# A change to a kernel

A Trainium2 kernel in raw Bass. Each change is traced through the code before it is run; then its result is given, and at the end why.

## The inputs

From the reference program:

~~~python
kernel_name = 'mk_conv_attn_hybrid_d4_conv_nchw512_r4_ca5826'
~~~

The reference program's inputs, by name, type and shape:

~~~text
x: float32 [4, 128, 16, 32]
L0_conv_w_qkv: float32 [128, 384]
L0_conv_b_qkv: float32 [384]
L0_conv_w_out: float32 [128, 128]
L0_conv_b_out: float32 [128]
L0_conv_gamma1: float32 [128]
L0_conv_beta1: float32 [128]
L0_conv_gamma2: float32 [128]
L0_conv_beta2: float32 [128]
L1_conv_Wq: float32 [192, 128]
L1_conv_Wk: float32 [192, 128]
L1_conv_Wv: float32 [128, 128]
L1_conv_Wout: float32 [128, 128]
L1_conv_bout: float32 [128]
L2_attn_in_proj_weight: float32 [384, 128]
L2_attn_in_proj_bias: float32 [384]
L2_attn_out_weight: float32 [128, 128]
L2_attn_out_bias: float32 [128]
L2_ffn_W1: float32 [512, 128]
L2_ffn_b1: float32 [512]
L2_ffn_W2: float32 [512, 512]
L2_ffn_b2: float32 [512]
L2_ffn_W3: float32 [128, 512]
L2_ffn_b3: float32 [128]
L3_attn_Wq: float32 [128, 128]
L3_attn_Wk: float32 [128, 128]
L3_attn_Wv: float32 [128, 128]
L3_attn_Wff1: float32 [128, 128]
L3_attn_bff1: float32 [128]
L3_attn_Wff2: float32 [128, 128]
L3_attn_bff2: float32 [128]
L3_ffn_gate_w: float32 [8, 128]
L3_ffn_base_w1: float32 [8, 256, 128]
L3_ffn_spline_w1: float32 [8, 256, 128, 8]
L3_ffn_scaler_w1: float32 [8, 256, 128]
L3_ffn_base_w2: float32 [8, 256, 128]
L3_ffn_spline_w2: float32 [8, 256, 128, 8]
L3_ffn_scaler_w2: float32 [8, 256, 128]
L3_ffn_base_w3: float32 [8, 128, 256]
L3_ffn_spline_w3: float32 [8, 128, 256, 8]
L3_ffn_scaler_w3: float32 [8, 128, 256]
~~~

## The kernel

This version passes the check below. Parts that the changes do not touch are left out, as marked.

~~~python
from contextlib import ExitStack
import numpy as np
import concourse.bass as bass
from concourse import mybir
F32 = mybir.dt.float32
BF16 = mybir.dt.bfloat16
F16 = mybir.dt.float16
ALU = mybir.AluOpType
ACT = mybir.ActivationFunctionType
AX = mybir.AxisListType
B = 4
C = 128
S = 512
P = 128
QT = S // P
HEADS = 8
DH = C // HEADS
VW = P + DH
HID = 512
KH = HID // P
NE = 8
FF = 256
NB = 8
NF = NB + 1
DIL = 4
WIN = 32
EMB = 64
STEPS = S - 1
# ... lines 29 to 38 stand in the diff
    def __init__(self, nc, stage):
        self.nc, self.stage, self.sem, self.per, self.n = nc, stage, {}, {}, {}
    def add(self, **per):
        for name, k in per.items():
            self.sem[name] = self.nc.alloc_semaphore(name=f"{self.stage}_{name}")
            self.per[name], self.n[name] = k, 0
    def up(self, ins, name, by=1):
        ins.then_inc(self.sem[name], by)
        self.n[name] += by
    def seq(self, eng, ins, name, i=None):
        self.up(ins, name)
        self.wait(eng, name, self.n[name], i)
    def wait(self, eng, name, n, i=None):
        if i is None:
            if n > 0:
                eng.wait_ge(self.sem[name], n)
        elif self.per[name]:
            eng.wait_ge(self.sem[name], i * self.per[name] + n)
    def check(self, *names):
        for name in names:
            assert self.n[name] == self.per[name], (name, self.n[name], self.per[name])
def layer_norm_pe(pe, sg, ones, src, sq, mean_ps, var_ps, k, i, src_sig, src_n):
    sg.wait(pe, src_sig, src_n, i)
    sg.up(pe.matmul(mean_ps, ones, src, start=True, stop=True), "ln_mean")
    sg.wait(pe, "ln_sq", k, i)
    sg.up(pe.matmul(var_ps, ones, sq, start=True, stop=True), "ln_var")
# ... lines 65 to 68 left out
    sg.up(act.activation(sd, var_ps, ACT.Sqrt, bias=eps), "ln_sd")
def layer_norm_dve(dve, sg, src, xc, sd, mean_ps, dst, k, i, gamma=None, beta=None):
    sg.wait(dve, "ln_mean", k, i)
    sg.seq(dve, dve.tensor_tensor(xc, src, mean_ps, ALU.subtract), "ln_cent", i)
# ... lines 73 to 79 left out
def global_attention(nc, t):
    UNITS = HEADS * QT
    with ExitStack() as ctx:
        def sb(name, shape, dt=F32):
            return ctx.enter_context(nc.sbuf_tensor(name, shape, dt))
        def ps(name):
            return ctx.enter_context(nc.psum_tensor(name, [P, S], F32))
        sg = Signals(nc, "global")
        sg.add(ga_loads=0, ga_loads_sp=0, x_load=16, gn_mm=2, dve_step=11, dve_gn=3, act_gn=1, gx=1, ln_mean=3, ln_var=3, ln_sq=3,
               ln_sd=3, ln_cent=3, ln_out=3, vones=0, x1_done=1, x2_done=1, ga_z=1)
        for l in (0, 1):
            sg.add(**{f"q_ps{l}": 1, f"k_ps{l}": 1, f"v_ps{l}": 1, f"q_done{l}": 1, f"k_done{l}": 1, f"v_done{l}": 1,
# ... lines 92 to 103 left out
        cols = sb("cols0", [P, 8])
        bvrow, onerow = sb("bvrow", [1, C]), sb("onerow", [1, P])
        w1 = {n: sb(n, [P, C]) for n in ("w1q", "w1k", "w1v", "w1o")}
# ... lines 107 to 111 left out
        col = lambda ap: ap.rearrange("(p o) -> p o", o=1)
        loads = [(t.ident[:], a["c_ident"]), (t.ones[:], a["c_ones"]), (t.hmask[:], a["c_hmask"]), (t.eps[:], a["c_eps"]),
# ... lines 114 to 128 left out
        def _(sp):
            for dst, src in loads[0::2]:
                sg.up(sp.dma_start(dst, src), "ga_loads_sp", 16)
            with sp.Fori(0, B) as i:
                sg.wait(sp, "x1_done", 0, i)
# ... lines 134 to 185 left out
        def attention_act(act, l, i):
# ... lines 187 to 197 left out
            def copy(u):
                h, j = u // QT, u % QT
                sg.wait(act, f"ptrans{l}", u + 1, i)
                if h >= 2:
                    sg.wait(act, f"pv{l}", h - 1, i)
# ... lines 203 to 210 left out
        def attention_dve(dve, l, i):
# ... lines 212 to 216 left out
            sg.wait(dve, f"v_ps{l}", 1, i)
# ... lines 218 to 237 left out
            sg.wait(dve, f"pv{l}", HEADS, i)
# ... lines 239 to 306 left out
def batch_attention(nc, t):
    with ExitStack() as ctx:
        def sb(name, shape, dt=F32):
            return ctx.enter_context(nc.sbuf_tensor(name, shape, dt))
        def ps(name):
            return ctx.enter_context(nc.psum_tensor(name, [P, S], F32))
        sg = Signals(nc, "batch")
        sg.add(ba_loads=0, zs_done=1, qkv_ps=B, qkv_done=B, ba_step=4 * B + 6, ba_shift=1, ba_exp=1, attn_done=B, ot_ps=1,
               ot_done=1, proj_ps=1, x3_done=1)
# ... lines 316 to 326 left out
        loads = [(w[:], a["bw_in"]), (wo[:], a["bw_out"]), (brow[:], a["L2_attn_in_proj_bias"].rearrange("(o n) -> o n", o=1)),
# ... lines 328 to 334 left out
        def _(pe):
            sg.wait(pe, "ba_loads", 16 * len(loads))
            with pe.Fori(0, QT) as i:
                sg.wait(pe, "zs_done", 1, i)
                for b in range(B):
# ... lines 340 to 342 left out
                    sg.up(pe.matmul(pq[b % 2][:, 0:3 * C], one[:], brow[:], start=False, stop=True), "qkv_ps")
# ... lines 344 to 350 left out
        def _(act):
            with act.Fori(0, QT) as i:
                for b in range(B):
                    sg.wait(act, "qkv_ps", b + 1, i)
                    sg.up(act.activation(qkv[:, b, :], pq[b % 2][:, 0:3 * C], ACT.Copy), "qkv_done")
                sg.wait(act, "ba_shift", 1, i)
                sg.up(act.activation(sc[:], sc[:], ACT.Exp, scale=DH ** -0.5), "ba_exp")
                sg.wait(act, "ot_ps", 1, i)
                sg.up(act.activation(oT[:].rearrange("p b n -> p (b n)"), pt[:], ACT.Copy), "ot_done")
        @block.vector
        def _(dve):
            with dve.Fori(0, QT) as i:
# ... lines 363 to 365 left out
                keys, values = qkv[:, :, C:2 * C], qkv[:, :, 2 * C:3 * C]
                cube = prod[:].rearrange("p (b c) -> p b c", b=B)
                for b in range(B):
                    query = qkv[:, b:b + 1, 0:C].to_broadcast([P, B, C])
                    sg.seq(dve, dve.tensor_tensor(cube, query, keys, ALU.mult), "ba_step", i)
                    sg.seq(dve, dve.tensor_reduce(sc[:, b].rearrange("p k h -> p (k h)"),
                                                  prod[:].rearrange("p (g d) -> p g d", d=DH), AX.X, ALU.add), "ba_step", i)
                bykey = sc[:].rearrange("p b k h -> p b h k")
                sg.seq(dve, dve.tensor_reduce(mx[:], bykey, AX.X, ALU.max), "ba_step", i)
                for b in range(B):
                    ins = dve.tensor_tensor(sc[:, b], sc[:, b], mx[:, b:b + 1, :].to_broadcast([P, B, HEADS]), ALU.subtract)
# ... lines 377 to 380 left out
                sg.seq(dve, dve.tensor_reduce(rs[:], bykey, AX.X, ALU.add), "ba_step", i)
                sg.seq(dve, dve.reciprocal(rs[:], rs[:]), "ba_step", i)
                for b in range(B):
# ... lines 384 to 386 left out
                                                  ALU.mult), "ba_step", i)
                    sg.seq(dve, dve.tensor_reduce(o[:, b, :], prod[:].rearrange("p (k c) -> p c k", k=B), AX.X, ALU.add), "ba_step", i)
                    ob = o[:, b, :].rearrange("p (h d) -> p h d", d=DH)
                    sg.seq(dve, dve.tensor_tensor(ob, ob, rs[:, b, :].rearrange("p (h o) -> p h o", o=1).to_broadcast([P, HEADS, DH]),
                                                  ALU.mult), "attn_done", i)
                sg.wait(dve, "proj_ps", 1, i)
                sg.seq(dve, dve.scalar_tensor_tensor(out=tile(t.x3), in0=pp[:].rearrange("p (b n) -> p b n", b=B), scalar=bo[:, 0:1],
                                                     in1=tile(t.x2), op0=ALU.add, op1=ALU.add), "x3_done", i)
        for name in sg.per:
            if sg.per[name]:
# ... lines 397 to 430 stand in the diff
        H1, H2 = sb("H1", [P, KH, 2, B], F16), sb("H2", [P, KH, 2, B], F16)
# ... lines 432 to 496 stand in the diff
            sg.up(pe.matmul(py[:, 0:B], t.ones[:], t.x3[:, :, 0], start=True, stop=True), "y_mm")
            sg.wait(pe, "y_act", 1)
            sg.up(pe.matmul(py[:, 0:B], t.ones[:], ysq[:], start=True, stop=True), "y_mm")
# ... lines 500 to 506 stand in the diff
            for m in range(KH):
                ins = pe.matmul(pv[:, NV + m:NV + m + 1], w1[:, P * m:P * m + P], b3[:], start=True, stop=True)
            sg.up(ins, "v_ps")
            sg.wait(pe, "scales", 2)
# ... lines 511 to 579 stand in the diff
            sg.seq(dve, dve.tensor_tensor(yc[:], t.x3[:, :, 0], py[:, 0:B], ALU.subtract), "y_step")
            sg.wait(dve, "y_act", 2)
            sg.seq(dve, dve.reciprocal(ysd[:], ysd[:]), "y_step")
# ... lines 583 to 594 stand in the diff
            sg.wait(dve, "wm_ps", 1)
            sg.seq(dve, dve.tensor_reduce(wpow[:], py[0:2, 0:P], AX.X, ALU.max), "scales")
            sg.seq(dve, dve.tensor_scalar(wpow[:], wpow[:], WLOW, None, ALU.max), "scales")
            bits = lambda x: x.bitcast(mybir.dt.int32)
            sg.seq(dve, dve.tensor_scalar(bits(wpow[:]), bits(wpow[:]), 255 << 23, None, ALU.bitwise_and), "scales")
            sg.seq(dve, dve.tensor_scalar(bits(winv[:]), bits(wpow[:]), -1, 254 << 23, ALU.mult, ALU.add), "scales")
            for n, x in enumerate((wpow, winv)):
                sg.seq(dve, dve.tensor_scalar(wdiag[:, 2 * n:2 * n + 2], t.ident[0:2, 0:2], x[:, 0:1], None, ALU.mult), "scales")
            sg.wait(dve, "wm_ps", 2)
# ... lines 604 to 686 stand in the diff
                sg.seq(dve, dve.tensor_tensor_scan(Y[:, b, 1:S], ones1[:, 0:STEPS], slope[:, 0:STEPS, b], y0[:, b:b + 1],
                                                   ALU.mult, ALU.add), "states")
            sg.seq(dve, dve.tensor_tensor(t.x4[:], t.x3[:], Y[:], ALU.add), "states")
        for name in sg.per:
            if sg.per[name]:
                sg.check(name)
class ExpertBuffers:
    LOADS = 16 * 9
    def __init__(self, sb, name, scalers=None):
        self.first, self.second = sb(f"W12_{name}", [P, 2, NF, FF]), sb(f"W3_{name}", [P, 2, NF, C])
        self.scalers = scalers or (sb("s12", [P, 2, FF]), sb("s3", [P, 2, C]))
    def load(self, sp, dram, e, loaded):
        first, second, (s12, s3) = self.first, self.second, self.scalers
        pick = lambda n: dram[n][bass.ds(e, 1)].rearrange("o p x -> (o p) x")
        for w in range(2):
            sp.dma_start(first[:, w, 0:NB, :].rearrange("p c o -> p (c o)"), pick(f"spline{w + 1}")).then_inc(loaded, 16)
            sp.dma_start(first[:, w, NB, :], pick(f"base{w + 1}")).then_inc(loaded, 16)
            sp.dma_start(s12[:, w, :], pick(f"scaler{w + 1}")).then_inc(loaded, 16)
        sp.dma_start(second[:, :, 0:NB, :].rearrange("p k c o -> p k (c o)"), pick("spline3").rearrange("p (k x) -> p k x", k=2)).then_inc(loaded, 16)
        sp.dma_start(second[:, :, NB, :], pick("base3").rearrange("p (k x) -> p k x", k=2)).then_inc(loaded, 16)
        sp.dma_start(s3[:], pick("scaler3").rearrange("p (k x) -> p k x", k=2)).then_inc(loaded, 16)
    def scale(self, pool, k, scaled):
        first, second, (s12, s3) = self.first, self.second, self.scalers
        c, o = k // 2, k % 2
        pool.tensor_tensor(first[:, o, c, :], first[:, o, c, :], s12[:, o, :], ALU.mult)
        pool.tensor_tensor(second[:, o, c, :], second[:, o, c, :], s3[:, o, :], ALU.mult).then_inc(scaled, 1)
def window_attention(nc, t):
    with ExitStack() as ctx:
        def sb(name, shape, dt=F32):
            return ctx.enter_context(nc.sbuf_tensor(name, shape, dt))
        def ps(name):
            return ctx.enter_context(nc.psum_tensor(name, [P, S], F32))
        R = DIL
        sg = Signals(nc, "window")
        sg.add(wa_loads=0, vzero=0, w_load=0, w_scaled=0, xb_done=1, dve_step=3, ln_mean=2, ln_var=2, ln_sq=2, ln_sd=2, ln_cent=2, ln_out=2,
               wq_ps=1, wk_ps=1, wv_ps=1, wq_done=1, wk_done=1, wv_done=1, wqm=HEADS, wscore=HEADS, wmask=HEADS, wmax=2 * HEADS,
               wprob=HEADS, wpadw=HEADS, wsum=3 * HEADS, wnorm=HEADS, wtrans=HEADS, wcopy=HEADS, wpv=HEADS, wo_done=1,
               f_ps=1, f_done=1, g_ps=1, g_done=1, x5_done=1, logit_ps=1, wa_end=3)
        xb, z, xc, sq, sd = (sb("w" + n, [P, S]) for n in ("xb", "z", "xc", "sq", "sd"))
        qT, kT, xa, f, g, x5, z5 = (sb("w" + n, [P, S]) for n in ("qT", "kT", "xa", "f", "g", "x5", "z5"))
        qm = [sb(f"wqm{n}", [P, S]) for n in range(2)]
# ... lines 728 to 731 left out
        w = {n: sb("wa_" + n, [P, C]) for n in ("q", "k", "v", "f1", "f2")}
        bias, gate, band, pads = sb("wa_bias", [P, 2]), sb("wa_gate", [P, NE]), sb("wa_band", [P, P]), sb("wa_pads", [P, 2])
        pS, pT, pM = [ps("wpS0"), ps("wpS1")], [ps("wpT0"), ps("wpT1")], [ps(f"wpM{n}") for n in range(3)]
        pO = ps("wpO")
        a = t.dram
        col = lambda ap: ap.rearrange("(p o) -> p o", o=1)
        loads = [(w["q"][:], a["L3_attn_Wq"]), (w["k"][:], a["L3_attn_Wk"]), (w["v"][:], a["L3_attn_Wv"]), (w["f1"][:], a["L3_attn_Wff1"]),
                 (w["f2"][:], a["L3_attn_Wff2"]), (bias[:, 0:1], col(a["L3_attn_bff1"])), (bias[:, 1:2], col(a["L3_attn_bff2"])),
# ... lines 740 to 744 left out
        def _(sp):
            for dst, src in loads:
                sg.up(sp.dma_start(dst, src), "wa_loads", 16)
            t.expert0.load(sp, a, 0, sg.sem["w_load"])
        @block.gpsimd
        def _(pool):
            sg.up(pool.memset(V[:], 0.0), "vzero")
            pool.wait_ge(sg.sem["w_load"], t.expert0.LOADS)
            for k in range(2 * NB):
                t.expert0.scale(pool, k, sg.sem["w_scaled"])
        @block.tensor
        def _(pe):
            sg.wait(pe, "wa_loads", 16 * len(loads))
# ... lines 758 to 806 left out
        def _(act):
            sg.wait(act, "wa_loads", 16 * len(loads))
# ... lines 809 to 832 left out
        def _(dve):
            sg.wait(dve, "wa_loads", 16 * len(loads))
# ... lines 835 to 888 left out
def experts(nc, t, out_dram):
    UT = 2 * B
    TURNS = NE // 2
    LOADS = ExpertBuffers.LOADS
    ITEMS = 2 * NB
# ... lines 894 to 898 left out
    with ExitStack() as ctx:
        def sb(name, shape, dt=F32):
            return ctx.enter_context(nc.sbuf_tensor(name, shape, dt))
        def ps(name):
            return ctx.enter_context(nc.psum_tensor(name, [P, S], F32))
        sg = Signals(nc, "experts")
# ... lines 905 to 908 left out
        sem = sg.sem
        FX = sb("FX", [P, NF, B * S])
        F2 = sb("F2", [P, NF, 2, S])
        W = [t.expert0, ExpertBuffers(sb, "odd", t.expert0.scalers)]
# ... lines 913 to 927 left out
        def _(sp):
            sp.dma_start(cen[:], a["c_centres"]).then_inc(sem["ex_const"], 16)
            W[1].load(sp, a, 1, sem["w_load1"])
            with sp.Fori(0, TURNS - 1) as i:
                sp.wait_ge(sem["l2_ps"], UT * i + B)
                W[0].load(sp, a, 2 * i + 2, sem["w_load0"])
                sp.wait_ge(sem["l2_ps"], UT * i + 2 * B)
                W[1].load(sp, a, 2 * i + 3, sem["w_load1"])
            sp.wait_ge(sem["out_done"], NE * B)
            sp.dma_start(out_dram, t.x5[:]).then_inc(sem["final"], 16)
            sp.wait_ge(sem["final"], 16)
        @block.gpsimd
        def _(pool):
            def x_items(b):
                for k in range(NB * b, NB * b + NB):
                    pool.wait_ge(sem["xcube"], k + 1)
                    pool.tensor_tensor(xslot(k), xslot(k), dist[k % D][:], ALU.subtract).then_inc(sem["xfeat"], 1)
            def turn(i, last):
                for m in range(UT):
                    base = ITEMS * UT * i + ITEMS * m
                    for k in range(ITEMS):
                        if m == 2:
                            if k == 0:
                                pool.wait_ge(sem["w_load1"], LOADS * i + LOADS)
                            W[1].scale(pool, k, sem["w_scaled"])
                        if m == 6 and not last:
                            if k == 0:
                                pool.wait_ge(sem["w_load0"], LOADS * i + LOADS)
                            W[0].scale(pool, k, sem["w_scaled"])
                        pool.wait_ge(sem["cube_done"], base + k + 1)
                        pool.tensor_tensor(slot(k), slot(k), dist[k % D][:], ALU.subtract).then_inc(sem["feat"], 1)
# ... lines 959 to 964 left out
        def _(pe):
            def first(par, b, group):
# ... lines 967 to 971 left out
            def turn(i, last):
                for m in range(UT):
# ... lines 974 to 1005 left out
                    ins.then_inc(sem["l2_ps"], 1)
# ... lines 1007 to 1015 left out
        def _(act):
            def squares(k, q2, done):
                act.activation(dist[k % D][:], pn[k % D][:], ACT.Square, scale=SIXTH).then_inc(sem[done], 1)
                act.activation(q2, qn[k % D][:], ACT.Square, scale=2 * SIXTH).then_inc(sem[done], 1)
            act.wait_ge(sem["ex_const"], 16)
            for b in range(B):
                if b:
                    act.wait_ge(sem["xsilu"], b)
                act.activation(gs[:], t.z[:, b, :], ACT.Tanh, scale=0.5).then_inc(sem["xtanh"], 1)
            for k in range(XIT + 1):
                if k < XIT:
                    if k >= D:
                        act.wait_ge(sem["xfeat"], k + 1 - D)
                    act.activation(dist[k % D][:], t.z[:, k // NB, :], ACT.Abs, scale=2.5, bias=cen[:, k % NB:k % NB + 1]).then_inc(sem["xabs"], 1)
# ... lines 1030 to 1035 left out
            def head(n, base):
                for o in range(2):
                    act.wait_ge(sem["l1_ps"], 4 * n + 2 * o + 2)
                    if o == 0:
                        act.wait_ge(sem["silu_done"], n)
                        act.wait_ge(sem["abs_done"], base)
                    act.activation(g[:, o, :], bank[2 * o][:], ACT.Copy).then_inc(sem["h1_done"], 1)
                for o in range(2):
# ... lines 1044 to 1046 left out
                    act.activation(F2[:, NB, o, :], g[:, o, :], ACT.Tanh, scale=0.5).then_inc(sem["th_done"], 1)
            def turn(i, last):
                for m in range(UT):
                    n = UT * i + m
                    base = ITEMS * UT * i + ITEMS * m
                    for k in range(ITEMS + 1):
                        if k < ITEMS:
                            act.wait_ge(sem["feat"], base + max(k + 1 - D, 0))
                            act.activation(dist[k % D][:], g[:, k % 2, :], ACT.Abs, scale=2.5,
                                           bias=cen[:, k // 2:k // 2 + 1]).then_inc(sem["abs_done"], 1)
                        if k:
                            act.wait_ge(sem["pq_done"], 2 * (base + k))
                            if k % 2:
# ... lines 1060 to 1062 left out
                                else:
                                    act.wait_ge(sem["l2_ps"], n)
# ... lines 1065 to 1067 left out
                    act.activation(gs[:], pg[:], ACT.Copy).then_inc(sem["gb_done"], 1)
# ... lines 1069 to 1075 left out
        def _(dve):
            def step(ins, name="gate_step", done=[0]):
                ins.then_inc(sem[name], 1)
                done[0] += 1
                dve.wait_ge(sem[name], done[0])
            def hats(k, done):
                dve.tensor_scalar(pn[k % D][:], dist[k % D][:], 2.0, -2.0, ALU.min, ALU.add).then_inc(sem[done], 1)
                dve.tensor_scalar(qn[k % D][:], dist[k % D][:], 1.0, -1.0, ALU.min, ALU.add).then_inc(sem[done], 1)
            def cubes(k, q2, count, sq, done):
# ... lines 1085 to 1087 left out
                dve.tensor_tensor(q2, q2, qn[k % D][:], ALU.mult).then_inc(sem[done], 1)
            for b in range(B):
                dve.wait_ge(sem["xtanh"], b + 1)
                step(dve.tensor_scalar(gs[:], gs[:], 0.5, 0.5, ALU.mult, ALU.add))
                dve.tensor_tensor(FX[:, NB, S * b:S * b + S], gs[:], t.z[:, b, :], ALU.mult).then_inc(sem["xsilu"], 1)
# ... lines 1093 to 1098 left out
            NT = B * QT
            wide = lambda x: x.rearrange("p (n o) -> p n o", o=1).to_broadcast([P, NT, NE])
# ... lines 1101 to 1116 left out
            step(dve.tensor_tensor(gt, gt, wide(gmx[:]), ALU.mult))
# ... lines 1118 to 1121 left out
            def silu(n):
# ... lines 1123 to 1126 left out
                for o in range(2):
                    x = F2[:, NB, o, :]
                    dve.wait_ge(sem["out_step"], 3 * n + o + 1)
                    ins = dve.tensor_tensor(x, x, g[:, o, :], ALU.mult)
                ins.then_inc(sem["silu_done"], 1)
            def turn(i, last):
                for m in range(UT):
                    n = UT * i + m
                    par, b = m // B, m % B
                    base = ITEMS * UT * i + ITEMS * m
# ... lines 1137 to 1139 left out
                    for k in range(ITEMS + 1):
                        if k < ITEMS:
                            dve.wait_ge(sem["abs_done"], base + k + 1)
# ... lines 1143 to 1145 left out
                        if k:
                            cubes(k - 1, slot(k - 1), base + k, "sq_done", "cube_done")
# ... lines 1148 to 1150 left out
                    dve.wait_ge(sem["l2_ps"], n + 1)
# ... lines 1152 to 1155 left out
            with dve.Fori(0, TURNS - 1) as i:
                turn(i, False)
            turn(TURNS - 1, True)
def shape_constants():
    f = np.float32
    head = np.arange(C) // DH
    nf, nt, H, W = 16, 16, 16, 32
    ln = np.log2(np.maximum(np.arange(0, H * nf, dtype=f), f(1)))
    ln[0] = -2.0
    ln = (ln.reshape(H, nf).T * np.arange(1, nf + 1, dtype=f)[:, None]).astype(f)
    freq = np.stack([np.cos(ln), np.sin(ln)], axis=1).reshape(2 * nf, H)
    k = np.arange(0, nt, dtype=f) + f(0.5)
    xs = np.arange(0, nt * W, dtype=f).reshape(W, nt).T
    theta = (k[:, None] * xs / f(W * nt) * f(6.283185307179586)).astype(f)
    time = np.stack([np.cos(theta), np.sin(theta)], axis=1).reshape(2 * nt, W)
# ... lines 1171 to 1180 stand in the diff
        "c_hmask": (head[:, None] == np.arange(HEADS)[None, :]).astype(f),
        "c_eps": np.full((P, 1), EPS, f),
        "c_group": ((a[:, None] // 4) == (a[None, :] // 4)).astype(f) / f(4),
        "c_emb": emb.astype(f),
        "c_onerow": np.ones((1, P), f),
# ... lines 1186 to 1192 stand in the diff
def conv_attn_hybrid(nc, dram, out_dram):
    t = Stage()
    t.dram = dram
    with ExitStack() as ctx:
        def sb(name, shape):
            return ctx.enter_context(nc.sbuf_tensor(name, shape, F32))
        t.ident, t.ones, t.hmask, t.eps = sb("ident", [P, P]), sb("ones", [P, P]), sb("hmask", [P, HEADS]), sb("eps", [P, 1])
        stream = sb("stream", [P, B, S])
        t.x2 = t.x3 = t.x4 = t.x5 = stream
        t.z, t.logits = sb("z_all", [P, B, S]), sb("logits_all", [P, B, QT, NE])
        t.expert0 = ExpertBuffers(sb, "even")
# ... lines 1204 to 1207 left out
def laid_out(x):
# ... lines 1209 to 1212 left out
    for n in ("W3", "b2", "b3"):
        a["L2_ffn_" + n] = x["L2_ffn_" + n]
    rows = lambda w, n: w.T.reshape(n, P, -1).transpose(1, 0, 2)
    a["ff_w1"], a["ff_w2"], a["ff_w3"] = x["L2_ffn_W1"].T, rows(x["L2_ffn_W2"], KH), rows(x["L2_ffn_W3"], KH)
    a["ff_b1"] = x["L2_ffn_b1"].reshape(KH, P).T
    a["gate_t"] = x["L3_ffn_gate_w"].T
    for n in (1, 2):
        a[f"spline{n}"] = x[f"L3_ffn_spline_w{n}"].transpose(0, 2, 3, 1).reshape(NE, P, -1)
        a[f"base{n}"] = x[f"L3_ffn_base_w{n}"].transpose(0, 2, 1)
        a[f"scaler{n}"] = x[f"L3_ffn_scaler_w{n}"].transpose(0, 2, 1)
    for n in ("spline", "base", "scaler"):
        w = x[f"L3_ffn_{n}_w3"].reshape(NE, C, 2, P, -1)
        a[n + "3"] = w.transpose(0, 3, 2, 4, 1).reshape(NE, P, -1)
    return a
def kernel(**inputs):
# ... lines 1228 to 1231 left out
    for name, v in {**laid_out({n: np.asarray(v) for n, v in inputs.items()}), **shape_constants()}.items():
        v = np.ascontiguousarray(v)
        arrays["in_" + name] = v
        dram[name] = nc.dram_tensor("in_" + name, v.shape, mybir.dt.from_np(v.dtype), kind="ExternalInput").ap()
    out = nc.dram_tensor("out_x", (B, C, S), F32, kind="ExternalOutput").ap()
    conv_attn_hybrid(nc, dram, out.rearrange("b c s -> c b s"))
    r = _run(nc, [arrays], core_ids=[0])
    return r.results[0]["out_x"].reshape(B, C, 16, 32)
~~~

## The check

Each version is built for the chip and then run in the instruction-level simulator with its race detector on. The run must end, and the outputs must be finite and agree with the reference within bounds. A version can fail by a data race, a semaphore race, a deadlock, NaN or inf, wrong values, a read of memory that it has not written, or a refusal by the build. The simulator fills memory that was never written with NaN and refuses most reads of bytes that still belong to an earlier tile.

## Change 1, to the kernel above

~~~diff
--- before.py
+++ after.py
@@ -29,10 +29,9 @@
 DT = 1.0 / STEPS
 HSCALE = 4096.0
 NP = 2
-BP = 3
 WMAX = 2.0 ** 14
 WLOW = 4.0
-UN = 7
+UN = 73
 EPS = 1e-5
 BIG = -1.0e30
 class Signals:
@@ -397,34 +396,31 @@
                 sg.check(name)
 def flow(nc, t):
     NV = KH * B
-    GROUPS = [(0, 1), (2,), (3,)]
-    G = len(GROUPS)
-    BLOCKS2 = [(0, 0), (1, 0), (2, 0), (1, 1), (0, 1), (2, 1), (1, 2), (0, 2), (2, 2)]
-    BLOCKS13 = [(0, 0), (0, 1), (1, 0), (2, 0), (2, 1), (1, 1), (1, 2), (2, 2), (0, 2)]
+    RED2, LOW2 = [(0, 1), (2,), (3,)], [(0, 1), (2,), (3,)]
+    TANH2 = HIGH2 = [(0, 1), (2, 3)]
+    RED13 = TANH1 = HIGH1 = LOW1 = [(0, 1), (2, 3)]
+    BLOCKS2 = [(1, 3), (1, 0), (0, 2), (0, 0), (1, 1), (0, 1), (2, 0), (2, 1), (3, 0), (3, 1), (2, 2), (1, 2), (3, 2), (0, 3), (3, 3), (2, 3)]
+    BLOCKS13 = [(0, 1), (1, 0), (0, 0), (1, 1), (1, 2), (1, 3), (2, 0), (2, 1), (3, 0), (3, 1), (2, 2), (2, 3), (0, 2), (3, 3), (0, 3), (3, 2)]
     with ExitStack() as ctx:
         def sb(name, shape, dt=F32):
             return ctx.enter_context(nc.sbuf_tensor(name, shape, dt))
-        def ps(name):
-            return ctx.enter_context(nc.psum_tensor(name, [P, S], F32))
         sg = Signals(nc, "flow")
-        sg.add(fl_loads=0, sel16=0, y_mm=0, y_step=0, y_act=0, w13_ps=0, w13_done=0, v_ps=0, prep=0, part=0, rest=0, b2_moved=0,
+        sg.add(fl_loads=0, y_mm=0, y_step=0, y_act=0, w13_ps=0, w13_done=0, v_ps=0, prep=0, part=0, rest=0,
                ones_set=0, wm_ps=0, scales=0, large_set=0, k_ps=0, slope=0, states=0)
-        step = dict(u1=4 * G, h1=4 * G, hi1=4 * G, in1=4 * G, l2_ps=4 * G, u2=4 * G, h2=4 * G, hi2=4 * G, in2=4 * G,
-                    l13_ps=4 * G, g13=4 * G, gsum=3, acc=1, v_shifted=2, hsum=3, hist=1)
+        step = dict(r13=4 * len(RED13), h1=4 * len(TANH1), hi1=4 * len(HIGH1), in1=4 * len(LOW1), l2_ps=4 * len(RED2), u2=4 * len(RED2),
+                    h2=4 * len(TANH2), hi2=4 * len(HIGH2), in2=4 * len(LOW2), l13_ps=4 * len(RED13), base=6, hsum=3, hist=1)
         sg.add(**{name: UN * k for name, k in step.items()})
         def wait(eng, name, n, w, i):
             sg.wait(eng, name, w * step[name] + n, i)
         w1, w3n, w2f, w13f, w3 = sb("w1", [P, HID]), sb("w3n", [P, HID]), sb("w2f", [P, KH, HID]), sb("w13f", [P, KH, HID]), sb("w3", [P, KH, C])
         W2, W13 = sb("W2", [P, NP, KH, HID], F16), sb("W13", [P, NP, KH, HID], F16)
-        b1, b2r, b2s, B2, b3 = sb("b1", [P, KH]), sb("b2r", [KH, P]), sb("b2s", [KH, BP, P], BF16), sb("B2", [BP * KH, P], BF16), sb("b3", [P, 1])
-        sel_f, sel = sb("sel_f", [BP * KH, 32]), sb("sel", [BP * KH, 32], BF16)
+        b1, b2, b3 = sb("b1", [P, KH]), sb("b2", [P, KH]), sb("b3", [P, 1])
         yc, ysq, ysd, y0, b3dt = sb("yc", [P, B]), sb("ysq", [P, B]), sb("ysd", [P, B]), sb("y0", [P, B]), sb("b3dt", [P, 1])
-        half_b, full_b = sb("half_b", [P, NV]), sb("full_b", [P, NV])
-        v_half, v_full, acc = sb("v_half", [P, NV]), sb("v_full", [P, NV]), sb("acc", [P, NV])
-        u1, u2, g = sb("u1", [P, NV]), sb("u2", [P, NV]), sb("g", [P, 4, NV])
-        g12, g012, gall = sb("g12", [P, NV]), sb("g012", [P, NV]), sb("gall", [P, NV])
+        wb3, hb = sb("wb3", [P, KH]), sb("hb", [P, NV])
+        r, u2 = sb("r", [P, 4, NV]), sb("u2", [P, NV])
+        third, minus, twice, base = sb("third", [P, NV]), sb("minus", [P, NV]), sb("twice", [P, NV]), sb("base", [P, NV])
         wmax, wpow, winv, wdiag = sb("wmax", [P, 2]), sb("wpow", [2, 1]), sb("winv", [2, 1]), sb("wdiag", [2, 4])
-        wscale, unscale2, coefs = sb("wscale", [P, 2]), sb("unscale2", [P, 1]), sb("coefs", [P, 3])
+        wscale, wup, unscale2, coefs = sb("wscale", [P, 2]), sb("wup", [P, 2]), sb("unscale2", [P, 1]), sb("coefs", [P, 3])
         wtop, large = sb("wtop", [P, 1]), sb("large", [P, 1], mybir.dt.int32)
         COEFS = [c * WLOW / WMAX / HSCALE for c in (DT / 2, DT, DT / 6)]
         h1, h2 = sb("h1", [P, NV]), sb("h2", [P, 4, NV])
@@ -432,65 +428,64 @@
         inner, outer, both = sb("inner", [P, NV]), sb("outer", [P, NV]), sb("both", [P, NV])
         hist = sb("hist_h", [P, KH, S, B])
         slope, Y, ones1 = sb("slope_d", [P, S, B]), sb("Y", [P, B, S]), sb("ones1", [P, S])
-        p2, p1, py, pv = [ps(f"p2_{n}") for n in range(G)], [ps(f"p1_{n}") for n in range(G)], ps("py"), ps("pv_ps")
-        pw = p1[0:2]
-        cols = lambda x, q: x[:, B * GROUPS[q][0]:B * GROUPS[q][-1] + B]
+        p1, p2 = (ctx.enter_context(nc.psum_tensor(n, [P, KH, S], F32)) for n in ("p1", "p2"))
+        pw = [p1[:, n, :] for n in range(2)]
+        py, pv = p2[:, 0, :], p2[:, 1, :]
+        cols = lambda x, q: x[:, B * q[0]:B * q[-1] + B]
         mb = lambda x: x.rearrange("p (m b) -> p m b", b=B)
-        parts = lambda x, q: x[:, 0:2 * B * len(GROUPS[q])].rearrange("p (m q b) -> p m b q", q=2, b=B)
-        splits = [(b2r[:], lambda q: b2s[:, q, :]), (w2f[:], lambda q: W2[:, q]), (w13f[:], lambda q: W13[:, q])]
+        terms = lambda x, q: x[:, q[0]:q[-1] + 1, 0:3 * B].rearrange("p m (q b) -> p m b q", b=B)
+        seed = lambda x: x[:, :, 2 * B:3 * B]
+        splits = [(w2f[:], lambda q: W2[:, q]), (w13f[:], lambda q: W13[:, q])]
         a = t.dram
+        col = lambda ap: ap.rearrange("(p o) -> p o", o=1)
         loads = [(w1[:], a["ff_w1"]), (w3n[:], a["L2_ffn_W3"]), (w2f[:], a["ff_w2"]), (w3[:], a["ff_w3"]), (b1[:], a["ff_b1"]),
-                 (b2r[:], a["L2_ffn_b2"].rearrange("(m p) -> m p", p=P)), (b3[:], a["L2_ffn_b3"].rearrange("(p o) -> p o", o=1)),
-                 (sel_f[:], a["c_sel"])]
+                 (b3[:], col(a["L2_ffn_b3"]))] + [(b2[:, m:m + 1], col(a["L2_ffn_b2"][P * m:P * m + P])) for m in range(KH)]
         block = ctx.enter_context(nc.Block())
         @block.sync
         def _(sp):
             for dst, src in loads:
                 sg.up(sp.dma_start(dst, src), "fl_loads", 16)
-            sg.wait(sp, "part", 7)
-            for q in range(BP):
-                sg.up(sp.dma_start(B2[KH * q:KH * q + KH, :], b2s[:, q, :]), "b2_moved", 16)
         @block.gpsimd
         def _(pool):
             sg.up(pool.memset(ones1[:], 1.0), "ones_set")
+            sg.up(pool.memset(minus[:], -4.0 / 3.0), "ones_set")
             sg.up(pool.memset(hist[:, :, STEPS:S, :], 0.0), "ones_set")
-            sg.wait(pool, "prep", 6)
-            sg.up(pool.tensor_tensor(v_half[:], u1[:], half_b[:], ALU.add), "v_shifted")
-            sg.up(pool.tensor_tensor(v_full[:], u1[:], full_b[:], ALU.add), "v_shifted")
-            sg.n["v_shifted"] = 0
+            sg.wait(pool, "ones_set", 3)
             with pool.Fori(0, STEPS // UN) as i:
                 for w in range(UN):
-                    wait(pool, "h2", 3 * G, w, i)
+                    wait(pool, "r13", len(RED13), w, i)
+                    sg.seq(pool, pool.tensor_tensor(third[:], r[:, 3, :], minus[:], ALU.mult), "base", i)
+                    sg.seq(pool, pool.tensor_tensor(third[:], third[:], r[:, 3, :], ALU.add), "base", i)
+                    sg.seq(pool, pool.tensor_tensor(third[:], third[:], hb[:], ALU.add), "base", i)
+                    wait(pool, "r13", 3 * len(RED13), w, i)
+                    sg.seq(pool, pool.tensor_tensor(twice[:], r[:, 1, :], r[:, 1, :], ALU.add), "base", i)
+                    sg.seq(pool, pool.tensor_tensor(twice[:], twice[:], r[:, 0, :], ALU.add), "base", i)
+                    sg.up(pool.tensor_tensor(base[:], twice[:], third[:], ALU.add), "base")
+                    wait(pool, "h2", 3 * len(TANH2), w, i)
                     sg.seq(pool, pool.tensor_tensor(inner[:], h2[:, 1, :], h2[:, 2, :], ALU.add), "hsum", i)
-                    wait(pool, "g13", 3 * G, w, i)
-                    sg.seq(pool, pool.tensor_tensor(g12[:], g[:, 1, :], g[:, 2, :], ALU.add), "gsum", i)
-                    sg.seq(pool, pool.tensor_tensor(g012[:], g12[:], g[:, 0, :], ALU.add), "gsum", i)
-                    sg.seq(pool, pool.tensor_tensor(gall[:], g12[:], g012[:], ALU.add), "gsum", i)
-                    wait(pool, "h2", 4 * G, w, i)
+                    wait(pool, "h2", 4 * len(TANH2), w, i)
                     sg.seq(pool, pool.tensor_tensor(outer[:], h2[:, 0, :], h2[:, 3, :], ALU.add), "hsum", i)
                     sg.seq(pool, pool.tensor_tensor(both[:], inner[:], outer[:], ALU.add), "hsum", i)
                     sg.up(pool.tensor_tensor(hist[:, :, bass.ds(UN * i + w, 1), :].rearrange("p m o b -> p m (o b)"), mb(both[:]),
                                              mb(inner[:]), ALU.add), "hist")
-                    wait(pool, "u1", G + 4 * G, w, i)
-                    sg.up(pool.tensor_tensor(v_half[:], u1[:], half_b[:], ALU.add), "v_shifted")
-                    sg.up(pool.tensor_tensor(v_full[:], u1[:], full_b[:], ALU.add), "v_shifted")
-        def product(pe, i, w, out, W, H, ready, n, done, blocks, seeded):
-            arrived, left = -1, [G] * G
-            for r, c in blocks:
-                if r > arrived:
-                    wait(pe, ready, n + r + 1, w, i)
-                    arrived = r
-                for m in GROUPS[c]:
-                    at = 2 * B * (m - GROUPS[c][0])
-                    for k in GROUPS[r]:
-                        for q in range(NP):
-                            first = left[c] == G and m == GROUPS[c][0] and k == GROUPS[r][0] and q == 0
-                            ins = pe.matmul(out[c][:, at:at + 2 * B], W[:, q, k, P * m:P * m + P], H[:, k, :, :].rearrange("p q b -> p (q b)"),
-                                            start=first and not seeded, stop=(left[c] == 1 and k == GROUPS[r][-1] and q == NP - 1),
-                                            skip_group_check=True)
-                left[c] -= 1
-                if left[c] == 0:
+        def product(pe, i, w, out, W, H, ready, rows, n_ready, done, columns, blocks):
+            arrived = 0
+            left, fresh = [KH] * KH, [True] * KH
+            owed = list(columns)
+            for k, m in blocks:
+                group = next(n for n, q in enumerate(rows) if k in q) + 1
+                if group > arrived:
+                    wait(pe, ready, n_ready + group, w, i)
+                    arrived = group
+                left[m] -= 1
+                for q in range(NP):
+                    ins = pe.matmul(out[:, m, 0:2 * B], W[:, q, k, P * m:P * m + P], H[:, k, :, :].rearrange("p q b -> p (q b)"),
+                                    start=fresh[m], stop=(left[m] == 0 and q == NP - 1), skip_group_check=True)
+                    fresh[m] = False
+                if owed and all(left[c] == 0 for c in owed[0]):
                     sg.up(ins, done)
+                    owed.pop(0)
+            assert not owed
         @block.tensor
         def _(pe):
             sg.wait(pe, "fl_loads", 16 * len(loads))
@@ -500,7 +495,7 @@
             for k in range(KH):
                 if k >= 2:
                     sg.wait(pe, "w13_done", k - 1)
-                sg.up(pe.matmul(pw[k % 2][:], w3n[:, P * k:P * k + P], w1[:], start=True, stop=True), "w13_ps")
+                sg.up(pe.matmul(pw[k % 2], w3n[:, P * k:P * k + P], w1[:], start=True, stop=True), "w13_ps")
             sg.wait(pe, "y_step", 3)
             for m in range(KH):
                 pe.matmul(pv[:, B * m:B * m + B], w1[:, P * m:P * m + P], y0[:], start=True, stop=True)
@@ -511,69 +506,60 @@
             sg.up(pe.transpose(py[0:2, :P], wmax[:], t.ident[:]), "wm_ps")
             sg.wait(pe, "scales", 8)
             sg.up(pe.matmul(py[:, 0:4], t.ones[0:2, :], wdiag[:], start=True, stop=True), "wm_ps")
-            sg.wait(pe, "rest", 6)
-            sg.wait(pe, "b2_moved", 16 * BP)
-            sg.wait(pe, "sel16", 1)
+            sg.wait(pe, "rest", 2)
             with pe.Fori(0, STEPS // UN) as i:
                 for w in range(UN):
                     for e in range(4):
-                        wait(pe, "u2", G * e, w, i)
-                        for q in range(G):
-                            pe.matmul(p2[q][:, 0:2 * B * len(GROUPS[q])], B2[:],
-                                      sel[:, 2 * B * GROUPS[q][0]:2 * B * (GROUPS[q][-1] + 1)], start=True, stop=False, skip_group_check=True)
-                        product(pe, i, w, p2, W2, H1, "in1", G * e, "l2_ps", BLOCKS2, True)
-                        wait(pe, "g13", G * e, w, i)
-                        product(pe, i, w, p1, W13, H2, "in2", G * e, "l13_ps", BLOCKS13, False)
+                        product(pe, i, w, p2, W2, H1, "in1", LOW1, len(LOW1) * e, "l2_ps", RED2, BLOCKS2)
+                        product(pe, i, w, p1, W13, H2, "in2", LOW2, len(LOW2) * e, "l13_ps", RED13, BLOCKS13)
             pe.wait_ge(sg.sem["hist"], STEPS)
-            pe.wait_ge(sg.sem["g13"], STEPS * step["g13"])
-            sg.wait(pe, "ones_set", 2)
+            pe.wait_ge(sg.sem["r13"], STEPS * step["r13"] + len(RED13))
+            sg.wait(pe, "ones_set", 3)
             BLK = S // 4
             for j in range(4):
                 if j >= 2:
                     sg.wait(pe, "slope", j - 1)
                 for k in range(KH):
-                    ins = pe.matmul(pw[j % 2][:], w3[:, k, :], hist[:, k, BLK * j:BLK * j + BLK, :].rearrange("p s b -> p (s b)"),
+                    ins = pe.matmul(pw[j % 2], w3[:, k, :], hist[:, k, BLK * j:BLK * j + BLK, :].rearrange("p s b -> p (s b)"),
                                     start=(k == 0), stop=(k == KH - 1))
                 sg.up(ins, "k_ps")
         @block.scalar
         def _(act):
-            sg.wait(act, "fl_loads", 16 * len(loads))
-            sg.up(act.activation(sel[:], sel_f[:], ACT.Copy), "sel16")
             sg.wait(act, "y_step", 1)
             sg.up(act.activation(ysq[:], yc[:], ACT.Square), "y_act")
             sg.wait(act, "y_mm", 2)
             sg.up(act.activation(ysd[:], py[:, 0:B], ACT.Sqrt, bias=t.eps[:]), "y_act")
             for k in range(KH):
                 sg.wait(act, "w13_ps", k + 1)
-                sg.up(act.activation(w13f[:, k, :], pw[k % 2][:], ACT.Copy), "w13_done")
+                sg.up(act.activation(w13f[:, k, :], pw[k % 2], ACT.Copy), "w13_done")
             sg.wait(act, "w13_done", KH)
-            for q in range(BP):
-                for n, (full, split) in enumerate(splits[:3 if q < NP else 1]):
+            for q in range(NP):
+                for n, (full, split) in enumerate(splits):
                     if q:
-                        sg.wait(act, "rest", 3 * (q - 1) + n + 1)
+                        sg.wait(act, "rest", 2 * (q - 1) + n + 1)
                     elif n == 0:
-                        sg.wait(act, "scales", 13)
+                        sg.wait(act, "scales", 14)
                     sg.up(act.activation(split(q), full, ACT.Copy), "part")
-            def steps(scale):
+            def steps(scale, factor):
                 with act.Fori(0, STEPS // UN) as i:
                     for w in range(UN):
-                        for e in range(4):
-                            for q in range(G):
-                                wait(act, "u1", G * e + q + 1, w, i)
-                                sg.up(act.activation(cols(h1, q), cols(u1, q), ACT.Tanh), "h1")
-                            for q in range(G):
-                                if e == 0 and q == 0:
-                                    wait(act, "hsum", 0, w, i)
-                                wait(act, "u2", G * e + q + 1, w, i)
+                        for e, c in enumerate((2, 0, 0, 1)):
+                            for n, q in enumerate(TANH1):
+                                wait(act, "r13", len(RED13) * e + n + 1, w, i)
+                                sg.up(act.activation(cols(h1, q), cols(r[:, (e + 3) % 4, :], q), ACT.Tanh, scale=factor[c]), "h1")
+                            if e == 0:
+                                wait(act, "hsum", 0, w, i)
+                            for n, q in enumerate(TANH2):
+                                wait(act, "u2", len(RED2) * e + (1, 3)[n], w, i)
                                 sg.up(act.activation(cols(h2[:, e, :], q), cols(u2, q), ACT.Tanh, scale=scale), "h2")
             sg.wait(act, "large_set", 1)
             is_large = act.value_load(large[0:1, 0:1], min_val=0, max_val=1)
             counted = dict(sg.n)
             with act.If(is_large == 0):
-                steps(WLOW / WMAX / HSCALE)
+                steps(WLOW / WMAX / HSCALE, COEFS)
             sg.n.update(counted)
             with act.Else():
-                steps(unscale2[:, 0:1])
+                steps(unscale2[:, 0:1], [coefs[:, n:n + 1] for n in range(3)])
         @block.vector
         def _(dve):
             sg.wait(dve, "y_mm", 1)
@@ -583,12 +569,9 @@
             sg.seq(dve, dve.tensor_tensor(y0[:], yc[:], ysd[:], ALU.mult), "y_step")
             sg.wait(dve, "v_ps", 1)
             wide = lambda x: x.rearrange("p (m o) -> p m o", o=1).to_broadcast([P, KH, B])
-            sg.seq(dve, dve.tensor_copy(h1[:, 0:KH], pv[:, NV:NV + KH]), "prep")
-            sg.seq(dve, dve.tensor_scalar(mb(half_b[:]), wide(h1[:, 0:KH]), DT / 2, None, ALU.mult), "prep")
-            sg.seq(dve, dve.tensor_scalar(mb(full_b[:]), wide(h1[:, 0:KH]), DT, None, ALU.mult), "prep")
+            sg.seq(dve, dve.tensor_copy(wb3[:], pv[:, NV:NV + KH]), "prep")
             sg.seq(dve, dve.tensor_scalar(b3dt[:], b3[:], DT, None, ALU.mult), "prep")
-            sg.seq(dve, dve.tensor_tensor(mb(u1[:]), mb(pv[:, 0:NV]), wide(b1[:]), ALU.add), "prep")
-            sg.seq(dve, dve.tensor_copy(u2[:, 0:1], u1[:, 0:1]), "prep")
+            sg.seq(dve, dve.tensor_tensor(mb(u2[:]), mb(pv[:, 0:NV]), wide(b1[:]), ALU.add), "prep")
             sg.seq(dve, dve.tensor_reduce(wmax[:, 0:1], w2f[:].rearrange("p k n -> p (k n)"), AX.X, ALU.max, apply_absolute_value=True), "scales")
             sg.wait(dve, "w13_done", KH)
             sg.seq(dve, dve.tensor_reduce(wmax[:, 1:2], w13f[:].rearrange("p k n -> p (k n)"), AX.X, ALU.max, apply_absolute_value=True), "scales")
@@ -604,83 +587,60 @@
             sg.seq(dve, dve.tensor_reduce(wtop[:], py[:, 0:2], AX.X, ALU.max), "prep")
             sg.seq(dve, dve.tensor_scalar(large[:], wtop[:], WLOW / C, None, ALU.is_gt), "large_set")
             sg.seq(dve, dve.tensor_scalar(wscale[:], py[:, 2:4], C * WMAX, None, ALU.mult), "scales")
+            sg.seq(dve, dve.tensor_scalar(wup[:], py[:, 2:4], C * WMAX * HSCALE, None, ALU.mult), "scales")
             sg.seq(dve, dve.tensor_scalar(unscale2[:], py[:, 0:1], C / WMAX / HSCALE, None, ALU.mult), "scales")
             for n, c in enumerate((DT / 2, DT, DT / 6)):
-                sg.seq(dve, dve.tensor_scalar(coefs[:, n:n + 1], py[:, 1:2], C / WMAX / HSCALE * c, None, ALU.mult), "prep")
-            for x, n in ((b2r[:], 0), (w2f[:], 0), (w13f[:], 1)):
-                sg.seq(dve, dve.tensor_scalar(x, x, wscale[0:x.shape[0], n:n + 1], None, ALU.mult), "scales")
-            for q in range(BP - 1):
-                for n, (full, split) in enumerate(splits[:3 if q < NP - 1 else 1]):
-                    sg.wait(dve, "part", 3 * q + n + 1)
+                sg.seq(dve, dve.tensor_scalar(coefs[:, n:n + 1], py[:, 1:2], C / WMAX / HSCALE * c, None, ALU.mult), "scales")
+            sg.seq(dve, dve.tensor_scalar(mb(hb[:]), wide(wb3[:]), wup[:, 1:2], None, ALU.mult), "prep")
+            sg.seq(dve, dve.tensor_scalar(seed(p2), wide(b2[:]), wup[:, 0:1], None, ALU.mult), "prep")
+            for x, n in ((w2f[:], 0), (w13f[:], 1)):
+                sg.seq(dve, dve.tensor_scalar(x, x, wscale[:, n:n + 1], None, ALU.mult), "scales")
+            for q in range(NP - 1):
+                for n, (full, split) in enumerate(splits):
+                    sg.wait(dve, "part", 2 * q + n + 1)
                     sg.seq(dve, dve.tensor_tensor(full, full, split(q), ALU.subtract), "rest")
-            sg.wait(dve, "part", 7)
-            for n in range(2):
-                sg.seq(dve, dve.tensor_copy(u2[:, n:n + 1], u1[:, n:n + 1]), "rest")
-            for q in range(G):
-                dve.tensor_copy(cols(u2, q), cols(u1, q)).then_inc(sg.sem["u1"], 1)
-            dve.wait_ge(sg.sem["u1"], G)
-            def split_h(h, H, layer, n, w, i):
-                def high(q):
-                    wait(dve, f"h{layer}", n + q + 1, w, i)
-                    Hq = H[:, GROUPS[q][0]:GROUPS[q][-1] + 1, 0, :]
-                    sg.up(dve.tensor_scalar(Hq, mb(cols(h, q)), HSCALE, None, ALU.mult), f"hi{layer}")
-                def low(q):
-                    wait(dve, f"hi{layer}", n + q + 1, w, i)
-                    Hq = H[:, GROUPS[q][0]:GROUPS[q][-1] + 1, :, :]
-                    sg.up(dve.scalar_tensor_tensor(out=Hq[:, :, 1, :], in0=mb(cols(h, q)), scalar=HSCALE, in1=Hq[:, :, 0, :],
-                                                   op0=ALU.mult, op1=ALU.subtract), f"in{layer}")
-                high(0)
-                if layer == 1:
-                    high(1)
-                    low(0)
-                    high(2)
-                else:
-                    low(0)
-                    high(1)
-                    high(2)
-                low(1)
-                low(2)
-            def steps(factor):
-                with dve.Fori(0, STEPS // UN) as i:
-                    for w in range(UN):
-                        for e, next_c in enumerate((0, 0, 1, 2)):
-                            n = G * e
-                            base = (v_half, v_half, v_full, acc)[e]
-                            def slope_v(q):
-                                wait(dve, "l13_ps", n + q + 1, w, i)
-                                sg.up(dve.tensor_reduce(mb(cols(g[:, e, :], q)), parts(p1[q], q), AX.X, ALU.add), "g13")
-                            def next_v(q):
-                                wait(dve, "g13", n + q + 1, w, i)
-                                sg.up(dve.scalar_tensor_tensor(out=cols(u1, q), in0=cols(g[:, e, :], q), scalar=factor[next_c],
-                                                               in1=cols(base, q), op0=ALU.mult, op1=ALU.add), "u1")
-                            split_h(h1, H1, 1, n, w, i)
-                            if e == 3:
-                                wait(dve, "gsum", 3, w, i)
-                                sg.seq(dve, dve.scalar_tensor_tensor(out=acc[:], in0=gall[:], scalar=factor[2], in1=v_full[:],
-                                                                     op0=ALU.mult, op1=ALU.add), "acc", i)
-                            for q in range(G):
-                                wait(dve, "l2_ps", n + q + 1, w, i)
-                                sg.up(dve.tensor_reduce(mb(cols(u2, q)), parts(p2[q], q), AX.X, ALU.add), "u2")
-                            split_h(h2[:, e, :], H2, 2, n, w, i)
-                            if e == 0:
-                                wait(dve, "v_shifted", 2, w, i)
-                            slope_v(0)
-                            slope_v(1)
-                            next_v(0)
-                            slope_v(2)
-                            next_v(1)
-                            next_v(2)
-            is_large = dve.value_load(large[0:1, 0:1], min_val=0, max_val=1)
-            counted = dict(sg.n)
-            with dve.If(is_large == 0):
-                steps(COEFS)
-            sg.n.update(counted)
-            with dve.Else():
-                steps([coefs[:, n:n + 1] for n in range(3)])
+            sg.wait(dve, "part", 2 * NP)
+            for n, q in enumerate(RED13):
+                dve.tensor_scalar(cols(r[:, 3, :], q), cols(u2, q), wup[:, 1:2], 6.0 / DT, ALU.mult, ALU.mult).then_inc(sg.sem["r13"], 1)
+            dve.wait_ge(sg.sem["r13"], len(RED13))
+            def high(h, H, layer, q, ready, w, i):
+                wait(dve, f"h{layer}", ready, w, i)
+                sg.up(dve.tensor_scalar(H[:, q[0]:q[-1] + 1, 0, :], mb(cols(h, q)), HSCALE, None, ALU.mult), f"hi{layer}")
+            def low(h, H, layer, q, ready, w, i):
+                wait(dve, f"hi{layer}", ready, w, i)
+                Hq = H[:, q[0]:q[-1] + 1, :, :]
+                sg.up(dve.scalar_tensor_tensor(out=Hq[:, :, 1, :], in0=mb(cols(h, q)), scalar=HSCALE, in1=Hq[:, :, 0, :],
+                                               op0=ALU.mult, op1=ALU.subtract), f"in{layer}")
+            with dve.Fori(0, STEPS // UN) as i:
+                for w in range(UN):
+                    for e in range(4):
+                        at1, at2 = len(HIGH1) * e, len(HIGH2) * e
+                        high(h1, H1, 1, (0, 1), at1 + 1, w, i)
+                        low(h1, H1, 1, (0, 1), at1 + 1, w, i)
+                        high(h1, H1, 1, (2, 3), at1 + 2, w, i)
+                        low(h1, H1, 1, (2, 3), at1 + 2, w, i)
+                        if e == 0:
+                            dve.scalar_tensor_tensor(out=seed(p1), in0=mb(r[:, 3, :]), scalar=1.0 / 3.0, in1=mb(hb[:]), op0=ALU.mult, op1=ALU.add)
+                        elif e == 2:
+                            dve.scalar_tensor_tensor(out=seed(p1), in0=mb(r[:, 3, :]), scalar=1.0 / 6.0, in1=mb(hb[:]), op0=ALU.mult, op1=ALU.add)
+                        elif e == 3:
+                            wait(dve, "base", 6, w, i)
+                            dve.scalar_tensor_tensor(out=seed(p1), in0=mb(r[:, 2, :]), scalar=2.0, in1=mb(base[:]), op0=ALU.mult, op1=ALU.add)
+                        for n, q in enumerate(RED2):
+                            wait(dve, "l2_ps", len(RED2) * e + n + 1, w, i)
+                            sg.up(dve.tensor_reduce(mb(cols(u2, q)), terms(p2, q), AX.X, ALU.add), "u2")
+                        high(h2[:, e, :], H2, 2, (0, 1), at2 + 1, w, i)
+                        low(h2[:, e, :], H2, 2, (0, 1), at2 + 1, w, i)
+                        high(h2[:, e, :], H2, 2, (2, 3), at2 + 2, w, i)
+                        low(h2[:, e, :], H2, 2, (2,), at2 + 2, w, i)
+                        low(h2[:, e, :], H2, 2, (3,), at2 + 2, w, i)
+                        for n, q in enumerate(RED13):
+                            wait(dve, "l13_ps", len(RED13) * e + n + 1, w, i)
+                            sg.up(dve.tensor_reduce(mb(cols(r[:, e, :], q)), terms(p1, q), AX.X, ALU.add), "r13")
             BLK = S // 4
             for j in range(4):
                 sg.wait(dve, "k_ps", j + 1)
-                sg.seq(dve, dve.tensor_scalar(slope[:, BLK * j:BLK * j + BLK, :].rearrange("p s b -> p (s b)"), pw[j % 2][:],
+                sg.seq(dve, dve.tensor_scalar(slope[:, BLK * j:BLK * j + BLK, :].rearrange("p s b -> p (s b)"), pw[j % 2],
                                               DT / 6, b3dt[:, 0:1], ALU.mult, ALU.add), "slope")
             sg.seq(dve, dve.tensor_copy(Y[:, :, 0], y0[:]), "states")
             for b in range(B):
@@ -1171,10 +1131,6 @@
     emb = np.concatenate([np.repeat(freq, W, axis=1), np.tile(time, (1, H))], axis=0)
     a = np.arange(P)
     outside = (np.maximum(0, WIN - a) + np.maximum(0, a + WIN - (P - 1))).astype(f)
-    sel = np.zeros((BP * KH, 2, 2, 2, B), f)
-    for part in range(BP):
-        for m in range(KH):
-            sel[KH * part + m, m // 2, m % 2, 0, :] = HSCALE
     return {
         "c_ident": np.eye(P, dtype=f),
         "c_ones": np.full((P, P), 1.0 / C, f),
@@ -1186,7 +1142,6 @@
         "c_band": np.where(np.abs(a[:, None] - a[None, :]) <= WIN, 0.0, BIG).astype(f),
         "c_pads": np.stack([np.where(outside > 0, 0.0, BIG).astype(f), outside], axis=1),
         "c_centres": np.tile((3.5 - np.arange(NB, dtype=f))[None, :], (P, 1)),
-        "c_sel": sel.reshape(BP * KH, 32),
     }
 class Stage:
     pass
~~~

### Trace

1. The diff, in order.
- Constants: `BP` goes, `UN` becomes 73.
- `flow` header: `GROUPS` is replaced by per-stage lists, with 16-entry `BLOCKS2` and `BLOCKS13`.
- Signals: `sel16` and `b2_moved` go. `u1`, `g13`, `gsum`, `acc`, `v_shifted` are replaced by `r13` and `base`.
- Buffers: `r`, `hb`, `wup`, `third`, `minus`, `twice`, `base`, `wb3`, `b2` arrive.
- PSUM: `p1`, `p2` become four banks each; `pw`, `py`, `pv` are slices of them.
- Loads: `b2` arrives by column; the sync-engine `B2` copies go.
- GpSimd: computes `base`. PE: `product` is rewritten and the bias matmul goes.
- ACT: the `fl_loads` wait and `sel` go; the split loop waits `scales` 14; tanh reads `r`.
- DVE setup: `prep` and `scales` are recounted and `seed(p2)` is written. The DVE loop is rewritten.
- Host: `c_sel` goes.

2. PSUM space and loop division. Two `[P, KH, S]` F32 tensors take 4 x 2 KiB each, so 8 banks, exactly the memory. `STEPS // UN` is 511 // 73 = 7 with no remainder, so `hist` is filled to index 510. Both fit.

3. Does `product` signal the right columns? In `BLOCKS2`, column 0 ends at index 8, column 1 at 9, column 2 at 12, column 3 at 15, so the signals for (0,1), (2,), (3,) come at 9, 12, 15. In `BLOCKS13`, columns 0 and 1 end by index 9, column 3 at 14, column 2 at 15, so the signals come at 9 and 15. Every (k, m) appears once. Each column is its own bank, so DVE reads finished banks while PE writes others. Closed.

4. Does `start=fresh[m]` destroy the seed in columns 8 to 11? The matmuls write columns 0 to 7. The Trainium skill's page on PSUM says the first matmul clears status bits over the bank and not data, and that unwritten bytes stay readable by VectorE. The seed therefore survives, which also lets e=1 reuse the e=0 seed of `p1`.

5. Recurrence. At e=0, `r0 = g0 + r3/3 + hb`; with factor DT/2 that is u + DT/2(g0 + b). At e=2 the r3/6 seed with factor DT gives the full step. At e=3, `2*r2 + 2*r1 + r0 + third` has 4/3 r3 + 5 hb from the r terms, and `third` adds -r3/3 + hb, giving r3 + 6 hb. The initial `r[:, 3]` is scaled by `wup` times 6/DT, which `factor[2]` undoes. The arithmetic is sound.

6. Loop counts. `r13` starts with 2 uncounted increments; ACT at e=0 waits 1 and 2, at e=1 waits 3 and 4, at w=72, e=3 waits 576 + 7 and 576 + 8 plus 584 i. GpSimd waits 2 for old `r3` and 6 for `r0`, `r1`. `base` is raised 3 + 2 + 1 = 6 times a step, and DVE waits 6 before the e=3 seed, hence before `r[:, 3]` is overwritten. `in1` 8, `in2` 12, `u2` 12, `h2` 8 match their producers; the tail waits `r13` at 511 x 8 + 2. These close.

7. `seed(p1)` carries no semaphore of its own. The next PE write to `p1` waits `in2`, raised by later DVE instructions that themselves depend on `l2_ps` and `h2`. Before the seed, the last round's `l13_ps` was met in full, and in the first trip `w13_done` KH was met. Against PE and ACT, closed by those waits.

8. `b2` and `hb` have writers: 4 column loads counted in `len(loads)`, and `wb3` from `pv` after `v_ps`. DVE starts behind `y_mm`, which PE raises after `fl_loads`, so the removed ACT wait is covered through `scales`.

9. Setup semaphore `scales`, counted. DVE raises it for `wmax[:, 0:1]` (1), `wmax[:, 1:2]` (2), the `wpow` reduce (3), the clamp (4), the mask (5), `winv` (6), and two `wdiag` (7, 8). PE's unchanged `sg.wait(pe, "scales", 2)` and `sg.wait(pe, "scales", 8)` agree. Before the change: `wscale` 9, `unscale2` 10, then `b2r`, `w2f`, `w13f` at 11, 12, 13, agreeing with the old ACT wait of 13.

10. After the change: `wscale` 9, `wup` 10, `unscale2` 11, and the three `coefs`, now under `"scales"` instead of `"prep"`, 12, 13, 14. Then `hb` and `seed(p2)` go under `"prep"`. Only then `for x, n in ((w2f[:], 0), (w13f[:], 1))` raises 15 and 16.

11. Is ACT held until 16 by something else? Its code is `sg.wait(act, "w13_done", KH)`, then at q=0, n=0 `sg.wait(act, "scales", 14)`, then `sg.up(act.activation(split(q), full, ACT.Copy), "part")` with `full` = `w2f[:]`; n=1 has no wait and reads `w13f`. `w13_done` is ACT's own signal. At `scales` 14 only the last `coefs` is known done, so ACT may read `w2f` while DVE writes `w2f` in place. For `w13f`, 16 is likewise unawaited.

12. Does any DVE wait order the reverse way? DVE's first `part` wait follows both scalings, so the scaling does not wait for ACT's read either. DVE has `hb` and `seed(p2)` in front, so ACT would start on unscaled `w2f`, and DVE would soon write the same bytes. The copies would also hold wrong halves, but the conflicting unordered access comes first.

13. Forecast: loop, PSUM and arithmetic hold. The setup wait of 14, against writes counted 15 and 16, leaves ACT's reads of `w2f` and `w13f` unordered with DVE's in-place writes on every schedule, so a data race report is expected first; wrong values would be the second consequence.

Verdict before the run: it fails with a data race (chance of passing: 3 in 100).

### Result

The version failed with a data race.

~~~text
RaceCondition: Single-core race (core 0)
WRITE(w2f) without proper synchronization with prior op READ(w2f) which is Activation instruction #579, but this WRITE is only synchronized with Activation instructions through #578.
Prior Instruction I-29388 : ACT Activation wait:S[flow_scales]>=14 out=[dt.float16@W2_set:[[4096, 128], [1, 2048]]] in=[dt.float32@w2f_set:[[2048, 128], [1, 2048]], 0, 1, 0] func=ActivationFunctionType.Copy  update:S[flow_part]++1
Current Instruction I-39268 : DVE TensorScalarPtr wait:S[flow_prep]>=6 out=[dt.float32@w2f_set:[[2048, 128], [1, 2048]]] in=[dt.float32@w2f_set:[[2048, 128], [1, 2048]], dt.float32@wscale_set:[[2, 128], [1, 1]]] op0=AluOpType.mult reverse0=False op1=AluOpType.bypass reverse1=False apply_transpose=False is_tensor_scalar_addr=False is_scalar_tensor_tensor=False is_tensor_tensor_scan=False negate_second_output=False  update:S[flow_scales]++1
~~~

## Trying a fix

Steps 10 to 12 found this fault. The prior read is ACT's copy of `w2f` to `W2` behind `S[flow_scales]>=14`; the current write is DVE's in-place `w2f` scaling, count 15, waiting only for `S[flow_prep]>=6`. The `w13f` scaling is 16, so ACT must wait for 16.

~~~diff
--- before.py
+++ after.py
@@ -539,5 +539,5 @@
                         sg.wait(act, "rest", 2 * (q - 1) + n + 1)
                     elif n == 0:
-                        sg.wait(act, "scales", 14)
+                        sg.wait(act, "scales", 16)
                     sg.up(act.activation(split(q), full, ACT.Copy), "part")
             def steps(scale, factor):
~~~

At 16 both in-place scalings have completed, so ACT's copies of `w2f` and, being later in its order, `w13f` read scaled weights. DVE reaches 16 before its first `part` wait, so the higher count cannot deadlock. The remaining risk is a fault in the rewritten loop that the race hid, such as the `seed(p1)` write without its own signal or the rescaled arithmetic; both hold on a recount. Chance of passing: 90 in 100.

The patched version passed the check.

The run confirms that 16 removes the reported race and that the rewritten loop and `seed(p1)` meet the check; the patched version was not run on a chip. It cures the fault by ordering both copies behind both scalings, and the change stays whole. The first copy needs only 15, so its overlap with the `w13f` scaling is given up, as under the original wait of 13. A wait of 15 there and 16 at `n == 1` would be another mend; it was not run.

## Why change 1 failed

The rule that decides the case comes from the Trainium skill: engines run in parallel and synchronise only through semaphores. Before the change, the ACT wait of 13 was the count after the scaling of `b2r`, `w2f` and `w13f`, so it covered all three inputs of the copies. A chip would be exposed too: if the high part were copied unscaled, the second part would hold the difference rounded to F16, so precision would likely be lost (not run).

The trace in hindsight. Steps 10 to 12 decided it, and the message confirms the `w2f` pair. The "second consequence" of step 13, wrong values, was not seen: the run stopped at the race. The other pair, `w13f`, is not in the message; the one wait at `n == 0` covers it in queue order, so the patched version has neither. The passing run also met no checker objection in the loop, seed and PSUM parts that steps 2 to 8 closed, which settles them for the simulator only.

To carry over. When a setup phase gains, loses or renames increments of a counted semaphore, recount it so that each wait reaches at least the last write its consumer needs, and check that any in-place update of the consumer's input after the awaited count is ordered after the consumer's read by another wait, as the `part` waits order the `rest` subtractions here.
